# A change to a kernel

A Trainium2 kernel in raw Bass. Each change is traced through the code before it is run; then its result is given, and at the end why.

## The inputs

From the reference program:

~~~python
kernel_name = 'mk_flamingo_gated_d2_seqx_r8_7cd373'
~~~

The reference program's inputs, by name, type and shape:

~~~text
x: float32 [4, 256, 256]
ctx_512: float32 [4, 256, 64]
g_xattn: float32 [2]
g_ffn: float32 [2]
L0_xattn_q_norm_w: float32 [256]
L0_xattn_k_norm_w: float32 [64]
L0_xattn_w_out: float32 [256, 256]
L0_ffn_w1: float32 [1024, 256]
L0_ffn_b1: float32 [1024]
L0_ffn_w2: float32 [256, 1024]
L0_ffn_b2: float32 [256]
L1_xattn_Wq: float32 [2048, 256]
L1_xattn_w_kc_q: float32 [16, 128, 192]
L1_xattn_w_kc_kv: float32 [16, 128, 64]
L1_xattn_W_qr: float32 [16, 192, 64]
L1_xattn_W_kr: float32 [16, 64, 64]
L1_xattn_Wo: float32 [256, 2048]
L1_ffn_router_w: float32 [64, 256]
L1_ffn_gate_up_proj: float32 [64, 128, 256]
L1_ffn_down_proj: float32 [64, 256, 64]
L1_ffn_shared_gate_w: float32 [64, 256]
L1_ffn_shared_up_w: float32 [64, 256]
L1_ffn_shared_down_w: float32 [256, 64]
L1_ffn_shared_expert_gate_w: float32 [1, 256]
~~~

## The kernel

This version passes the check below. Parts that the changes do not touch are left out, as marked.

~~~python
from contextlib import ExitStack
import numpy as np
import concourse.bass as bass
from concourse import mybir
ALU = mybir.AluOpType
ACT = mybir.ActivationFunctionType
AX = mybir.AxisListType
F32 = mybir.dt.float32
F32R = mybir.dt.float32r
BF16 = mybir.dt.bfloat16
P = 128
SEQS, T, D = 4, 256, 256
TILES = SEQS * T // P
TOK = SEQS * T
DC = 64
KD = D // P
# ... lines 17 to 20 left out
QH, HD = 16, 16
# ... lines 22 to 28 left out
LH, LK, LQ, LR = 16, 128, 192, 64
HP = LH // 2
FCH = 2 * LQ // P
QUERY_UNITS = ((), (), (), (0, 1), (2,), (3, 4), (5,), ())
E, EI, TOPK = 64, 64, 8
EP = E // 2
EW = KD * 2 * P + D
TB = 2
BLK = TOK // TB
# ... lines 38 to 42 left out
    at, out = 0, {}
# ... lines 44 to 47 left out
def shape_constants():
# ... lines 49 to 52 left out
        at, w = tabs[name]
# ... lines 54 to 75 left out
    cos, sin = np.cos(aq), np.sin(aq)
# ... lines 77 to 80 left out
def pair_order(a):
    half = LQ // 2
    lo, hi = (a[:, n * half:(n + 1) * half].reshape((LQ,) + a.shape[2:]) for n in range(2))
    return np.stack([lo[:P], hi[:P], np.concatenate([lo[P:], hi[P:]])])
class OwnSteps:
    def __init__(self, eng, sem, per_round):
        self.eng, self.sem, self.per_round = eng, sem, per_round
        self.base, self.n = 0, 0
    def round(self, r):
        assert self.n in (0, self.per_round), self.n
        self.base, self.n = r * self.per_round, 0
    def __call__(self, ins):
        self.n += 1
        ins.then_inc(self.sem, 1)
        self.eng.wait_ge(self.sem, self.base + self.n)
    def done(self):
        assert self.n == self.per_round, (self.n, self.per_round)
def flamingo_program(nc, x, ctx, consts, params, woutT, w1T, w2T, wq, wkcq, wqr, wkr, wkckv, woT,
# ... lines 99 to 101 left out
    with ExitStack() as stack:
        room = [stack]
        def sb(name, shape, dt=F32):
            return room[0].enter_context(nc.sbuf_tensor(name, shape, dt))
        def sem(name):
            return stack.enter_context(nc.semaphore(name))
        pair_bank = [stack.enter_context(nc.psum_tensor(f"pair_bank{i}", [P, 2, 512], F32)) for i in range(4)]
        bank = [pair_bank[i // 2][:, i % 2, :] for i in range(8)]
# ... lines 110 to 117 left out
        var_eps = sb("var_eps", [P, TILES])
        rstd = sb("rstd", [P, TILES])
        xn = sb("xn", [P, TILES, D])
# ... lines 121 to 124 left out
            return c_sb[:, at:at + w]
        def param(name):
# ... lines 127 to 141 stand in the diff
        kn = sb("kn", [P, TILES, DC])
        kr = sb("kr", [P, TILES, DC])
        ktmp = sb("ktmp", [P, TILES, DC])
# ... lines 145 to 185 left out
        hscale = [sb(f"hscale{k}", [P, 1]) for k in range(2)]
        hdeq = [sb(f"hdeq{k}", [P, 1]) for k in range(2)]
# ... lines 188 to 194 stand in the diff
        wsg_sb = sb("wsg_sb", [P, KD, P])
        zeros_bf = sb("zeros_bf", [P, BLK], BF16)
        e_raw = [sb(f"e_raw{k}", [P, EW]) for k in range(2)]
        room[0] = ExitStack()
        gq = sb("gq", [P, KD, FCH, P])
        gq_hi = sb("gq_hi", [P, KD, FCH, P], F32R)
# ... lines 201 to 209 stand in the diff
        ctxT = sb("ctxT", [P, HP * TOK])
# ... lines 211 to 216 stand in the diff
        top8 = sb("top8", [P, TILES, TOPK])
        chosen = sb("chosen", [P, TILES, E])
# ... lines 219 to 240 left out
        silu_done, sgate_done, up_used, act_ready = sem("silu_done"), sem("sgate_done"), sem("up_used"), sem("act_ready")
        act_hi_ready, act_lo_ready, down_done = sem("act_hi_ready"), sem("act_lo_ready"), sem("down_done")
# ... lines 243 to 261 stand in the diff
        w_abs_ready = sem("w_abs_ready")
        w_sum_ready = sem("w_sum_ready")
# ... lines 264 to 273 left out
        y_ready, x2_done = sem("y_ready"), sem("x2_done")
# ... lines 275 to 307 left out
        def _(sp):
            sp.dma_start(x_sb[:], x.rearrange("(i p) d -> p i d", p=P)).then_inc(x_in, 16)
            sp.dma_start(ctx_sb[:], ctx.rearrange("(i p) d -> p i d", p=P)).then_inc(ctx_in, 16)
            sp.dma_start(par[:], params).then_inc(par_in, 16)
            sp.dma_start(c_sb[:], consts).then_inc(c_in, 16)
            sp.dma_start(w1_raw[:], w1T.rearrange("p k n -> p (k n)")).then_inc(w1_in, 16)
            sp.dma_start(w2_raw[:], w2T.rearrange("p k n -> p (k n)")).then_inc(w2_in, 16)
            sp.dma_start(wout_sb[:], woutT).then_inc(wout_in, 16)
            def latent_weights(hp, first):
# ... lines 317 to 334 stand in the diff
                    latent_weights(hp, False)
            if STOP >= 4:
                sp.wait_ge(x2_done, TILES)
                sp.dma_start(router_sb[:], routerT).then_inc(router_in, 16)
                sp.dma_start(wsg_sb[:], wsg).then_inc(router_in, 16)
                for n in range(2):
                    sp.dma_start(e_raw[n][:], experts[n]).then_inc(e_in[n], 16)
                with sp.Fori(0, EP // 2 - 1) as i:
                    for k in range(2):
                        n = 2 * i + 2 + k
                        sp.wait_ge(e_lo_ready, n - 1)
                        sp.dma_start(e_raw[k][:], experts[bass.ds(n, 1)].rearrange("o p w -> p (o w)")).then_inc(e_in[k], 16)
                sp.wait_ge(e_lo_ready, EP - 1)
                sp.dma_start(e_raw[0][:], experts[EP]).then_inc(e_in[0], 16)
                for b in range(SEQS):
                    sp.wait_ge(x4_done, b + 1)
                    rows = out[b * T:(b + 1) * T, :].rearrange("(i p) d -> p i d", p=P)
                    sp.dma_start(rows, x_sb[:, 2 * b:2 * b + 2, :]).then_inc(stored, 16)
                sp.wait_ge(stored, 16 * SEQS)
            if STOP == 3:
                sp.wait_ge(x3_done, TILES)
            if STOP == 1:
                sp.wait_ge(x1_done, SEQS)
# ... lines 358 to 362 left out
        def attention_a_pool(g):
# ... lines 364 to 371 left out
            def repeat_keys(b):
# ... lines 373 to 377 left out
                for i in range(2):
                    src = kr[:, bass.ds(2 * b + i, 1), :].rearrange("p o (g d) -> p (o g) d", d=HD)
# ... lines 380 to 382 left out
            def pads(b, c, first):
# ... lines 384 to 393 left out
                for kt in range(2):
                    src = ctx_sb[:, bass.ds(2 * b + kt, 1), 2 * c * HD:2 * (c + 1) * HD]
                    src = src.rearrange("p o (g d) -> p (o g) d", d=HD).unsqueeze(2).broadcast_to([P, 2, 4, HD])
                    dst = vflat[c][kt].rearrange("p (g n) e -> p g n e", g=2)[:, :, :, 0:HD]
                    last = nc.gpsimd.tensor_copy(dst, src)
                last.then_inc(vpad_ready, 1)
            def ternary_weights():
                g.wait_ge(w_scale_ready, 1)
                own = OwnSteps(g, pool_w, 4)
                for n, (w, q) in enumerate(((w1_raw, w1q), (w2_raw, w2q))):
                    own(nc.gpsimd.tensor_scalar(w[:], w[:], w_scale[:, n:n + 1], ROUND, ALU.mult, ALU.add))
                    own(nc.gpsimd.tensor_scalar(w[:], w[:], ROUND + 1, ROUND - 1, ALU.min, ALU.max))
                    nc.gpsimd.tensor_scalar(q[:].rearrange("p k n -> p (k n)"), w[:], -ROUND, 1.0,
                                            ALU.add, ALU.mult).then_inc(wq_ready, 1)
# ... lines 408 to 412 left out
            with g.Fori(0, SEQS - 1) as b:
                repeat_keys(b + 1)
                for c in range(CHUNKS):
# ... lines 416 to 442 stand in the diff
                nc.gpsimd.tensor_tensor(gq_lo[:], gq[:], gq_hi[:].bitcast(F32), ALU.subtract).then_inc(gq_lo_ready, 1)
            def rope(p, n):
                for part, after in ((slice(0, 2), 2), (slice(2, 3), 3)):
# ... lines 446 to 451 stand in the diff
            with g.Fori(1, HP) as p:
# ... lines 453 to 455 left out
        def experts_pool(g):
            def low_weights(n, k):
                g.wait_ge(e_hi_ready, n + 1)
                nc.gpsimd.tensor_tensor(e_lo[k][:], e_raw[k][:], e_hi[k][:].bitcast(F32), ALU.subtract).then_inc(e_lo_ready, 1)
            def low_act(t, k):
# ... lines 461 to 463 left out
                nc.gpsimd.tensor_tensor(act_lo[k][:], act_w[k][:], act_hi[k][:].bitcast(F32), ALU.subtract).then_inc(act_lo_ready, 1)
            g.wait_ge(x2_done, TILES)
# ... lines 466 to 502 left out
        def attention_a_act(act):
            def evacuate_qk(b, c, first):
                act.wait_ge(qkT_ready, CHUNKS * b + c + 1)
                if not first:
                    act.wait_ge(scores_ready, PAIRS * (b - 1) + 4 * (c + 1))
                    act.wait_ge(kpad_ready, CHUNKS * (b - 1) + c + 1)
                nc.scalar.copy(qT[c][:], bank[6][:, 0:T])
                nc.scalar.copy(kT[c][:], bank[6][:, T:2 * T]).then_inc(qkT_sb, 1)
            def exps(b, s, early):
                act.wait_ge(negmax_ready, PAIRS * b + s + 1)
                if not early:
                    act.wait_ge(pT_ready, 2 * (PAIRS * b + s - 3))
                for j in range(2):
                    for k, lo, hi in ((j, P, 3 * P), (2 + j, 0, P)):
                        last = nc.scalar.activation(probs[s % 4][:, j, lo:hi], pair_bank[s % 2][:, j, lo:hi], ACT.Exp,
                                                    bias=negmax[s % 4][:, k:k + 1], accum_out=psums[s % 4][:, k:k + 1])
                last.then_inc(exp_done, 1)
# ... lines 520 to 558 left out
        def mlp_act(act):
            act.wait_ge(b_var, 1)
            nc.scalar.activation(rstd[:], var_eps[:], ACT.Sqrt).then_inc(b_root, 1)
            for n in range(2):
                act.wait_ge(aT_ready, n + 1)
                src = bank[6 + n].bitcast(BF16).rearrange("p (k t) -> p k t", k=KD)
# ... lines 565 to 572 left out
            def evacuate(t, k):
                act.wait_ge(hqT_ready, t + 1)
                if not (isinstance(t, int) and t < 2):
                    act.wait_ge(y_ready, t - 1)
                nc.scalar.copy(hqT[k][:], bank[4].bitcast(BF16).rearrange("p (c t) -> p c t", c=HK)).then_inc(hqT_sb, 1)
# ... lines 578 to 589 left out
        def experts_act(act):
# ... lines 591 to 594 left out
            def select(n, k):
                src = const("expertsel")[:, bass.ds(2 * (n - 1), 2)].unsqueeze(2).broadcast_to([P, 2, EI])
# ... lines 597 to 618 left out
            for n in range(TB):
                act.wait_ge(combT_ready, n + 1)
                nc.scalar.copy(combT[:, n * BLK:(n + 1) * BLK], bank[n]).then_inc(combT_sb, 1)
# ... lines 622 to 637 left out
            for n in range(KD * TB):
# ... lines 639 to 652 stand in the diff
                cut = P - half
                for dk in range(KD):
                    src = bank[6 + dk][:, 0:2 * LQ].rearrange("p (j s e) -> p j s e", j=2, s=2)
                    nc.scalar.copy(gq[:, dk, 0:2, 0:half], src[:, 0])
                    nc.scalar.copy(gq[:, dk, 0:2, half:P], src[:, 1, :, 0:cut])
                    last = nc.scalar.copy(gq[:, dk, 2, :].rearrange("p (s e) -> p s e", s=2), src[:, 1, :, cut:half])
                last.then_inc(gq_sb, 1)
                act.wait_ge(gq_sb, p + 1)
                nc.scalar.copy(gq_hi[:], gq[:]).then_inc(gq_hi_ready, 1)
# ... lines 662 to 679 stand in the diff
                if not early:
                    act.wait_ge(lpT_ready, n - 3)
                for i in range(2):
                    last = nc.scalar.activation(lprobs[u % 4][:, i, :], bank[u % 2][:, i * T:(i + 1) * T], ACT.Exp,
                                                bias=lneg[u % 4][:, i:i + 1], accum_out=lsum[u % 4][:, i:i + 1])
# ... lines 685 to 720 stand in the diff
            if STOP >= 2:
# ... lines 722 to 726 left out
        def attention_a_pe(pe):
# ... lines 728 to 741 left out
            def scores(b, s, early):
                c, h = s // 4, 2 * (s % 4)
                if s % 4 == 0:
                    pe.wait_ge(qkT_sb, CHUNKS * b + c + 1)
                    pe.wait_ge(kpad_ready, CHUNKS * b + c + 1)
                if not early:
                    pe.wait_ge(exp_done, PAIRS * b + s - 1)
                for j in range(2):
                    dst = pair_bank[s % 2][:, j]
                    nc.tensor.matmul(dst[:, 0:3 * P], ident_bf[:], mask[:], start=True, stop=False)
                    nc.tensor.matmul(dst[:, 0:P], qT[c][:, 0:P], kpad[c][:, h + j, 0:P], start=False, stop=False)
                    last = nc.tensor.matmul(dst[:, P:3 * P], qT[c][:, P:2 * P], kpad[c][:, h + j, :],
                                            start=False, stop=True)
                last.then_inc(scores_ready, 1)
            def turn_probs(b, s, first):
                pe.wait_ge(probs_ready, PAIRS * b + s + 1)
                for j in range(2):
                    if not (first and s == 0):
                        pe.wait_ge((pT_sb_dve, pT_sb_act)[j], PAIRS * b + s)
                    dst, src = bank[4 + j], probs[s % 4][:, j]
                    nc.tensor.transpose(dst[:, 0:P], src[:, 0:P], ident)
                    nc.tensor.transpose(dst[:, P:2 * P], src[:, P:2 * P], ident)
                    nc.tensor.transpose(dst[:, 2 * P:3 * P], src[:, 2 * P:3 * P], ident).then_inc(pT_ready, 1)
            def values(b, s, first):
# ... lines 766 to 776 left out
                for j in range(2):
                    h = 2 * (s % 4) + j
                    cols = slice(h * P, (h + 1) * P)
# ... lines 780 to 864 left out
        def experts_pe(pe):
            pe.wait_ge(xd_ready, 1)
            for n in range(KD * TB):
                k, half = n // 2, n % 2
# ... lines 869 to 883 left out
            def gate(n, blk, ek):
                t = 2 * n + blk
                early = isinstance(t, int) and t < 2
                cols = slice(blk * BLK, (blk + 1) * BLK)
# ... lines 888 to 896 left out
            def up(n, blk, ek):
                t = 2 * n + blk
                cols = slice(blk * BLK, (blk + 1) * BLK)
# ... lines 900 to 937 left out
            pe.wait_ge(combT_sb, TB)
# ... lines 939 to 950 left out
            for b in range(SEQS):
                blk = b // 2
                pe.wait_ge(acc_sb, KD * TB if blk else KD * TB - 1)
                for i in range(2):
                    for f in range(KD):
                        at = (2 * b + i) * P
# ... lines 957 to 981 stand in the diff
                        last = nc.tensor.matmul(bank[6 + dk][:, j * LQ:(j + 1) * LQ], wq_sb[:, j, dk * P:(dk + 1) * P],
                                                wkcq_sb[:, j, :], start=True, stop=True)
                last.then_inc(gq_ready, 1)
# ... lines 985 to 1008 stand in the diff
                    for m, (w, h) in enumerate(((gq_hi, hT_hi), (gq_lo, hT_hi), (gq_hi, hT_lo))):
                        last = nc.tensor.matmul(bank[6 + v % 2], w[:, dk, f, :], h[:, dk, cols],
                                                start=(dk == 0 and m == 0), stop=(dk == KD - 1 and m == 2))
# ... lines 1012 to 1103 stand in the diff
            for i in range(TILES):
                if i >= 4:
                    pe.wait_ge(x3_done, i - 3)
                for hp in range(HP):
                    last = nc.tensor.matmul(bank[i % 4][:, 0:D], ctxT[:, hp * TOK + i * P:hp * TOK + (i + 1) * P],
                                            mout[:, hp * D:(hp + 1) * D], start=(hp == 0), stop=(hp == HP - 1))
# ... lines 1110 to 1202 left out
            def normalise(b, s):
                dve.wait_ge(exp_done, PAIRS * b + s + 1)
                soft(nc.vector.reciprocal(pinv[s % 4][:], psums[s % 4][:]))
                for j in range(2):
                    nc.vector.tensor_scalar(probs[s % 4][:, j, P:3 * P], probs[s % 4][:, j, P:3 * P],
                                            pinv[s % 4][:, j:j + 1], None, ALU.mult)
                for j in range(2):
                    last = nc.vector.tensor_scalar(probs[s % 4][:, j, 0:P], probs[s % 4][:, j, 0:P],
                                                   pinv[s % 4][:, 2 + j:3 + j], None, ALU.mult)
                last.then_inc(probs_ready, 1)
# ... lines 1213 to 1323 left out
        def experts_dve(dve):
            dve.wait_ge(c_stats, TILES)
            own = OwnSteps(dve, dve_d, 3)
# ... lines 1327 to 1350 left out
            nc.vector.tensor_tensor(comb2[:, :, E:2 * E].bitcast(F32R), comb[:], comb2[:, :, 0:E],
                                    ALU.subtract).then_inc(comb_ready, 1)
            link.done()
            def weigh(t, k, weights, ready, count):
                dve.wait_ge(silu_done, t + 1)
                dve.wait_ge(up_ready, t + 1)
                nc.vector.tensor_tensor(act_u[:], silu[k][:], bank[5], ALU.mult).then_inc(up_used, 1)
# ... lines 1358 to 1361 left out
                nc.vector.tensor_tensor(act_w[k][:], act_u[:], weights, ALU.mult).then_inc(act_ready, 1)
# ... lines 1363 to 1372 left out
            for b in range(SEQS):
                dve.wait_ge(y_turned, b + 1)
                xs = x_sb[:, 2 * b:2 * b + 2, :].rearrange("p i d -> p (i d)")
# ... lines 1376 to 1387 stand in the diff
            def turn(p, v, first):
                n, f = v // FCH, v % FCH
                dve.wait_ge(lq_ready, 6 * p + v + 1)
                if f == 0 and not first:
                    dve.wait_ge(qr_done, TB * (p - 1) + n + 1)
                by_seq = lambda a: a.rearrange("p (b t) -> p b t", b=2)
                src = by_seq(bank[6 + v % 2])
                def times(dst, table, rows, to):
                    shape = [rows.stop - rows.start, 2, T]
# ... lines 1397 to 1406 left out
            def maxima(hp, u):
                dve.wait_ge(ls_ready, 2 * SEQS * hp + u + 1)
                nc.vector.tensor_reduce(lneg[u % 4][:], bank[u % 2].rearrange("p (i k) -> p i k", i=2), AX.X,
                                        ALU.max, negate=True).then_inc(lneg_ready, 1)
            def normalise(hp, u):
                dve.wait_ge(lexp_done, 2 * SEQS * hp + u + 1)
                soft(nc.vector.reciprocal(linv[u % 4][:], lsum[u % 4][:]))
                for i in range(2):
# ... lines 1415 to 1426 stand in the diff
                    maxima(hp, u)
# ... lines 1428 to 1445 stand in the diff
                                               in1=x_sb[:, i, :], op0=ALU.mult, op1=ALU.add).then_inc(x3_done, 1)
                dve.wait_ge(x3_done, i + 1)
# ... lines 1448 to 1457 left out
def laid_out(i):
    f = {k: np.ascontiguousarray(v) for k, v in i.items()}
    c = np.ascontiguousarray
    def rows(*vs):
        return c(np.broadcast_to(np.concatenate([v.reshape(-1) for v in vs])[None], (P, sum(v.size for v in vs))))
    wqr = f["L1_xattn_W_qr"]
# ... lines 1464 to 1471 stand in the diff
    gu = np.concatenate([shared, gu], 0).transpose(0, 4, 2, 1, 3).reshape(EP + 1, KD, P, 2, P)
    gu = gu.transpose(0, 2, 1, 3, 4)
    dn = f["L1_ffn_down_proj"].reshape(EP, 2, D, EI)
    sdn = np.zeros((1, 2, D, EI), dn.dtype)
    sdn[0, 0] = f["L1_ffn_shared_down_w"]
    dn = np.concatenate([sdn, dn], 0).transpose(0, 1, 3, 2).reshape(EP + 1, P, D)
    kmaj = lambda w: c(w.T.reshape(-1, P, w.shape[0]).transpose(1, 0, 2))
    return {
        "x": f["x"].reshape(TOK, D), "ctx": f["ctx_512"].reshape(TOK, DC),
        "consts": shape_constants(),
# ... lines 1482 to 1492 stand in the diff
    }
# ... lines 1494 to 1504 left out
~~~

## The check

Each version is built for the chip and then run in the instruction-level simulator with its race detector on. The run must end, and the outputs must be finite and agree with the reference within bounds. A version can fail by a data race, a semaphore race, a deadlock, NaN or inf, wrong values, a read of memory that it has not written, or a refusal by the build. The simulator fills memory that was never written with NaN and refuses most reads of bytes that still belong to an earlier tile. The race detector takes semaphore waits and drains, with what follows from them, as order. Queue order serves between TensorE's matmuls and transposes, except in the row-tile case below; on another engine it does not order a compute instruction's write after an earlier compute instruction's read, whatever the distance. It also counts as data races, when nothing orders them, two engines on one PSUM bank and 32-partition quadrant, reads included; two matmuls from different row tiles of one tiling mode into one bank and quadrant; and two Pool instructions in which different Q7 cores both read or both write the same 16 partitions, the cores being counted from each operand's start partition. A wait on an engine's compute instruction covers its earlier compute instructions. Most reads of SBUF or PSUM bytes last written under another tensor's name are refused, padding included.

## Change 1, to the kernel above

~~~diff
--- before.py
+++ after.py
@@ -127,15 +127,13 @@
             at, w = pars[name]
             return par[:, at:at + w]
         ident = const("ident")
-        kvr = sb("kvr", [P, TILES, 3 * DC])
-        kvT = sb("kvT", [P, TOK])
+        kv_both = sb("kv_both", [P, TILES, 2, DC])
         wq_sb = sb("wq_sb", [P, 2, D])
         wkcq_sb = sb("wkcq_sb", [P, 2, LQ])
-        wqr_sb = sb("wqr_sb", [P, FCH, P])
-        wkr_sb = sb("wkr_sb", [P, 2, LR])
+        wqrT_sb = sb("wqrT_sb", [P, FCH * P])
+        wkrT_sb = sb("wkrT_sb", [P, P])
         wkckv_sb = sb("wkckv_sb", [P, 2, DC])
         woT_sb = sb("woT_sb", [P, 2, D])
-        krT = [[sb(f"krT{e}{j}", [P, TOK]) for j in range(2)] for e in range(2)]
         w_mean = sb("w_mean", [P, 2])
         room[0] = ExitStack()
         kvtmp = sb("kvtmp", [P, TILES, DC])
@@ -188,7 +186,6 @@
         yb = [sb(f"yb{k}", [P, D]) for k in range(2)]
         room[0].close()
         room[0] = stack
-        hT = sb("hT", [P, KD, TOK])
         hT_hi = sb("hT_hi", [P, KD, TOK], F32R)
         hT_lo = sb("hT_lo", [P, KD, TOK], F32R)
         router_sb = sb("router_sb", [P, KD, E])
@@ -201,9 +198,16 @@
         gq_lo = sb("gq_lo", [P, KD, FCH, P], F32R)
         own_cos = [sb(f"own_cos{n}", [P, FCH, BLK]) for n in range(TB)]
         partner_sin = [sb(f"partner_sin{n}", [P, FCH, BLK]) for n in range(TB)]
-        qrT = [sb(f"qrT{e}", [P, TOK]) for e in range(2)]
+        qk = sb("qk", [P, FCH, P])
+        kv_both_hi = sb("kv_both_hi", [P, TILES, P], F32R)
+        kv_both_lo = sb("kv_both_lo", [P, TILES, P], F32R)
+        keys_hi = sb("keys_hi", [P, SEQS, 2, T], F32R)
+        keys_lo = sb("keys_lo", [P, SEQS, 2, T], F32R)
+        q_hi = sb("q_hi", [P, TOK], F32R)
+        q_lo = sb("q_lo", [P, TOK], F32R)
         lprobs = [sb(f"lprobs{k}", [P, 2, T]) for k in range(4)]
-        lprobsT = [sb(f"lprobsT{k}", [P, 2, T]) for k in range(2)]
+        pT_hi = [sb(f"pT_hi{k}", [P, 2, 2, T], F32R) for k in range(2)]
+        pT_lo = [sb(f"pT_lo{k}", [P, 2, 2, T], F32R) for k in range(2)]
         lneg = [sb(f"lneg{k}", [P, 2]) for k in range(4)]
         lsum = [sb(f"lsum{k}", [P, 2]) for k in range(4)]
         linv = [sb(f"linv{k}", [P, 2]) for k in range(4)]
@@ -211,6 +215,7 @@
         mout = sb("mout", [P, HP * D])
         room[0].close()
         room[0] = stack
+        hT = sb("hT", [P, KD, TOK])
         logits = sb("logits", [P, TILES, E])
         rmax = sb("rmax", [P, TILES])
         rexp = sb("rexp", [P, TILES, E])
@@ -243,19 +248,20 @@
         acc_sb, y_turned, x4_done = sem("acc_sb"), sem("y_turned"), sem("x4_done")
         wq_in, wkcq_in, wqr_in = sem("wq_in"), sem("wkcq_in"), sem("wqr_in")
         wkr_in, wkckv_in, woT_in = sem("wkr_in"), sem("wkckv_in"), sem("woT_in")
-        kv_own, kvr_ready, kvT_ready, kvT_sb = sem("kv_own"), sem("kvr_ready"), sem("kvT_ready"), sem("kvT_sb")
+        kv_own, kv_ready, kv_split = sem("kv_own"), sem("kv_ready"), sem("kv_split")
+        keysT_ready, keys_hi_ready, keys_lo_ready, keys_zero = (
+            sem("keysT_ready"), sem("keys_hi_ready"), sem("keys_lo_ready"), sem("keys_zero"))
         c_var, c_root, dve_c, xn_ready = sem("c_var"), sem("c_root"), sem("dve_c"), sem("xn_ready")
-        hT_ready, hT_sb = sem("hT_ready"), sem("hT_sb")
+        hT_ready, hT_hi_ready, hT_lo_ready = sem("hT_ready"), sem("hT_hi_ready"), sem("hT_lo_ready")
         gq_ready, gq_sb = sem("gq_ready"), sem("gq_sb")
         mout_ready, mout_sb = sem("mout_ready"), sem("mout_sb")
-        kr_done, krT_sb = sem("kr_done"), sem("krT_sb")
+        qk_ready, qk_sb = sem("qk_ready"), sem("qk_sb")
         gq_hi_ready, gq_lo_ready = sem("gq_hi_ready"), sem("gq_lo_ready")
-        hTc_split = sem("hTc_split")
         lq_ready, lq_turned, roped = sem("lq_ready"), sem("lq_turned"), sem("roped")
-        qr_done, qrT_sb = sem("qr_done"), sem("qrT_sb")
+        qr_done, q_hi_ready, q_lo_ready = sem("qr_done"), sem("q_hi_ready"), sem("q_lo_ready")
         ls_ready, lneg_ready, lexp_done, lprobs_ready = sem("ls_ready"), sem("lneg_ready"), sem("lexp_done"), sem("lprobs_ready")
-        lpT_ready, lpT_sb, lpv_done, ctxT_sb = sem("lpT_ready"), sem("lpT_sb"), sem("lpv_done"), sem("ctxT_sb")
-        dve_l, lpv_half = sem("dve_l"), sem("lpv_half")
+        lpT_ready, pT_hi_ready, pT_lo_ready = sem("lpT_ready"), sem("pT_hi_ready"), sem("pT_lo_ready")
+        lpv_done, ctxT_sb, dve_l = sem("lpv_done"), sem("ctxT_sb"), sem("dve_l")
         x3_ready, x3_done = sem("x3_ready"), sem("x3_done")
         b_stats, c_stats = sem("b_stats"), sem("c_stats")
         w1_in, w2_in = sem("w1_in"), sem("w2_in")
@@ -317,18 +323,14 @@
                 def load(dst, src, arrived, used, count):
                     if not first:
                         sp.wait_ge(used, hp * count)
-                    a = src[bass.ds(hp, 1)].rearrange("o p a b -> p (o a) b")
-                    sp.dma_start(dst[:], a).then_inc(arrived, 16)
+                    a = src[bass.ds(hp, 1)].rearrange("o p w -> p (o w)")
+                    sp.dma_start(dst[:].rearrange("p a b -> p (a b)") if len(dst.shape) == 3 else dst[:], a).then_inc(arrived, 16)
                 load(wq_sb, wq, wq_in, gq_ready, 1)
                 load(wkcq_sb, wkcq, wkcq_in, gq_ready, 1)
                 load(wkckv_sb, wkckv, wkckv_in, mout_ready, 1)
                 load(woT_sb, woT, woT_in, mout_ready, 1)
-                if not first:
-                    sp.wait_ge(kr_done, TB * hp)
-                sp.dma_start(wkr_sb[0:DC], wkr[bass.ds(hp, 1)].rearrange("o p a b -> p (o a) b")).then_inc(wkr_in, 16)
-                if not first:
-                    sp.wait_ge(qr_done, TB * hp)
-                sp.dma_start(wqr_sb[:], wqr[bass.ds(hp, 1)].rearrange("o p c r -> p (o c) r")).then_inc(wqr_in, 16)
+                load(wkrT_sb, wkr, wkr_in, qk_ready, 1)
+                load(wqrT_sb, wqr, wqr_in, qk_ready, 1)
             if STOP >= 3:
                 latent_weights(0, True)
                 with sp.Fori(1, HP) as hp:
@@ -416,27 +418,19 @@
                     pads(b + 1, c, False)
         def latent_kv_pool(g):
             own = OwnSteps(g, kv_own, 4)
-            own(nc.gpsimd.memset(kvr[:], 0.0))
-            nc.gpsimd.memset(wkr_sb[DC:P], 0.0).then_inc(kvr_ready, 1)
-            g.wait_ge(kvr_ready, 1)
-            nc.gpsimd.memset(kvT[DC:P], 0.0).then_inc(kvr_ready, 1)
-            g.wait_ge(kvr_ready, 2)
-            for e in range(2):
-                for j, rows in enumerate((slice(LR, P), slice(0, LR))):
-                    nc.gpsimd.memset(krT[e][j][rows], 0.0).then_inc(kvr_ready, 1)
-                    g.wait_ge(kvr_ready, 3 + 2 * e + j)
-            g.wait_ge(kvr_ready, 6)
             half = DC // 2
             cos = const("cosk").rearrange("p (i d) -> p i d", d=DC).unsqueeze(1).broadcast_to([P, SEQS, 2, DC])
             sin = const("sink").rearrange("p (i d) -> p i d", d=DC)
             c4 = ctx_sb[:].rearrange("p (b i) d -> p b i d", i=2)
             t4 = kvtmp[:].rearrange("p (b i) d -> p b i d", i=2)
+            kv4 = kv_both[:, :, 0, :].rearrange("p (b i) d -> p b i d", i=2)
             for lo, other in ((0, half), (half, 0)):
                 own(nc.gpsimd.tensor_tensor(t4[:, :, :, lo:lo + half], c4[:, :, :, other:other + half],
                                             sin[:, :, lo:lo + half].unsqueeze(1).broadcast_to([P, SEQS, 2, half]), ALU.mult))
-            mid = kvr[:].rearrange("p (b i) e -> p b i e", i=2)[:, :, :, DC:2 * DC]
-            own(nc.gpsimd.tensor_tensor(mid, c4, cos, ALU.mult))
-            nc.gpsimd.tensor_tensor(mid, mid, t4, ALU.add).then_inc(kvr_ready, 1)
+            own(nc.gpsimd.tensor_tensor(kv4, c4, cos, ALU.mult))
+            own(nc.gpsimd.tensor_tensor(kv4, kv4, t4, ALU.add))
+            own.done()
+            nc.gpsimd.tensor_copy(kv_both[:, :, 1, :], kv_both[:, :, 0, :]).then_inc(kv_ready, 1)
         def latent_pool(g):
             def low_gq(p):
                 g.wait_ge(gq_hi_ready, p + 1)
@@ -446,6 +440,16 @@
                     g.wait_ge(lq_turned, 6 * p + 3 * n + after)
                     nc.gpsimd.tensor_tensor(own_cos[n][:, part], own_cos[n][:, part], partner_sin[n][:, part],
                                             ALU.add).then_inc(roped, 1)
+            g.wait_ge(x2_done, TILES)
+            for n in range(4):
+                keys, j = (keys_hi, keys_lo)[n // 2], n % 2
+                rows = (slice(DC, P), slice(0, DC))[j]
+                nc.gpsimd.memset(keys[rows, :, j, :].bitcast(F32), 0.0).then_inc(keys_zero, 1)
+                g.wait_ge(keys_zero, n + 1)
+            kv = kv_both[:].rearrange("p i j d -> p i (j d)")
+            nc.gpsimd.tensor_copy(kv_both_hi[:], kv).then_inc(kv_split, 1)
+            g.wait_ge(kv_split, 1)
+            nc.gpsimd.tensor_tensor(kv_both_lo[:], kv, kv_both_hi[:].bitcast(F32), ALU.subtract).then_inc(kv_split, 1)
             low_gq(0)
             rope(0, 0)
             rope(0, 1)
@@ -639,14 +643,6 @@
                 nc.scalar.activation(hT[:, n // 2, (n % 2) * BLK:(n % 2 + 1) * BLK], bank[n], ACT.Copy,
                                      scale=tg[:, 3:4]).then_inc(acc_sb, 1)
         def latent_act(act):
-            act.wait_ge(c_var, 1)
-            nc.scalar.activation(rstd[:], var_eps[:], ACT.Sqrt).then_inc(c_root, 1)
-            act.wait_ge(kvT_ready, 1)
-            nc.scalar.copy(kvT[0:DC, 0:BLK], bank[0][0:DC, :])
-            nc.scalar.copy(kvT[0:DC, BLK:TOK], bank[1][0:DC, :]).then_inc(kvT_sb, 1)
-            for n in range(KD * TB):
-                act.wait_ge(hT_ready, n + 1)
-                nc.scalar.copy(hT[:, n // 2, (n % 2) * BLK:(n % 2 + 1) * BLK], bank[4 + n]).then_inc(hT_sb, 1)
             def evacuate_gq(p):
                 act.wait_ge(gq_ready, p + 1)
                 half = LQ // 2
@@ -662,18 +658,19 @@
             def evacuate_mout(p):
                 act.wait_ge(mout_ready, p + 1)
                 nc.scalar.copy(mout[:, bass.ds(p * D, D)], bank[5][:, 0:D]).then_inc(mout_sb, 1)
-            def evacuate_keys(p, e, first):
-                act.wait_ge(kr_done, TB * (p + 1))
-                if not first:
-                    act.wait_ge(ls_ready, 2 * SEQS * (p - 1))
-                for n in range(TB):
-                    for j in range(2):
-                        rows = slice(j * LR, (j + 1) * LR)
-                        last = nc.scalar.copy(krT[e][j][rows, n * BLK:(n + 1) * BLK], bank[6 + n][rows, :])
-                last.then_inc(krT_sb, 1)
-            def evacuate_queries(p, n, e):
+            def evacuate_qk(p):
+                act.wait_ge(qk_ready, p + 1)
+                nc.scalar.copy(qk[:], bank[6][:, 0:FCH * P].rearrange("p (c d) -> p c d", c=FCH)).then_inc(qk_sb, 1)
+            def high_queries(p, n):
                 act.wait_ge(qr_done, TB * p + n + 1)
-                nc.scalar.copy(qrT[e][:, n * BLK:(n + 1) * BLK], bank[5]).then_inc(qrT_sb, 1)
+                nc.scalar.copy(q_hi[:, n * BLK:(n + 1) * BLK], bank[5]).then_inc(q_hi_ready, 1)
+            def high_probs(hp, u, first):
+                b, i = u // 2, u % 2
+                act.wait_ge(lpT_ready, 2 * SEQS * hp + u + 1)
+                if not (first and b < 2):
+                    act.wait_ge(lpv_done, SEQS * hp + b - 1)
+                nc.scalar.copy(pT_hi[b % 2][:, :, i, :], bank[2 + u % 2].rearrange("p (k t) -> p k t", k=2)
+                               ).then_inc(pT_hi_ready, 1)
             def exps(hp, u, early):
                 n = 2 * SEQS * hp + u
                 act.wait_ge(lneg_ready, n + 1)
@@ -685,36 +682,56 @@
                 last.then_inc(lexp_done, 1)
             def evacuate_ctx(hp, b):
                 act.wait_ge(lpv_done, SEQS * hp + b + 1)
-                nc.scalar.copy(ctxT[:, bass.ds(hp * TOK + b * T, T)], bank[4][:, 0:T]).then_inc(ctxT_sb, 1)
-            def pair(hp, e, first, last):
+                src = bank[4].rearrange("p (i j t) -> p i j t", i=2, j=2)
+                for j in range(2):
+                    rows = slice(j * DC, (j + 1) * DC)
+                    dst = ctxT[rows, bass.ds(hp * TOK + b * T, T)].rearrange("p (i t) -> p i t", i=2)
+                    last = nc.scalar.copy(dst, src[rows, :, j, :])
+                last.then_inc(ctxT_sb, 1)
+            def pair(hp, first, last):
                 for u in range(2 * SEQS):
-                    if u == 5 or u == 7:
+                    exps(hp, u, first and u < 4)
+                    if u >= 2:
+                        high_probs(hp, u - 2, first)
+                    if u in (5, 7):
                         evacuate_ctx(hp, (u - 5) // 2)
-                    exps(hp, u, first and u < 4)
-                    if u == 0 and not last:
+                    if last:
+                        continue
+                    if u == 0:
                         evacuate_gq(hp + 1)
-                    if u == 1 and not last:
-                        evacuate_keys(hp + 1, 1 - e, first)
-                    if u == 2 and not last:
+                    if u == 1:
+                        evacuate_qk(hp + 1)
+                    if u == 2:
                         evacuate_mout(hp + 1)
-                    if u == 7 and not last:
-                        evacuate_queries(hp + 1, 0, 1 - e)
+                    if u == 7:
+                        high_queries(hp + 1, 0)
+                high_probs(hp, 6, first)
+                high_probs(hp, 7, first)
                 evacuate_ctx(hp, 2)
                 if not last:
-                    evacuate_queries(hp + 1, 1, 1 - e)
+                    high_queries(hp + 1, 1)
                 evacuate_ctx(hp, 3)
             evacuate_gq(0)
+            for n in range(TB):
+                act.wait_ge(keysT_ready, n + 1)
+                for j in range(2):
+                    rows = slice(j * DC, (j + 1) * DC)
+                    last = nc.scalar.copy(keys_hi[rows, 2 * n:2 * n + 2, j, :],
+                                          bank[4 + n][rows].rearrange("p (b t) -> p b t", b=2))
+                last.then_inc(keys_hi_ready, 1)
+            evacuate_qk(0)
+            act.wait_ge(c_var, 1)
+            nc.scalar.activation(rstd[:], var_eps[:], ACT.Sqrt).then_inc(c_root, 1)
+            for n in range(KD * TB):
+                act.wait_ge(hT_ready, n + 1)
+                nc.scalar.copy(hT_hi[:, n % 2, (n // 2) * BLK:(n // 2 + 1) * BLK], bank[n]).then_inc(hT_hi_ready, 1)
             evacuate_mout(0)
-            evacuate_keys(0, 0, True)
-            evacuate_queries(0, 0, 0)
-            evacuate_queries(0, 1, 0)
-            pair(0, 0, True, False)
-            pair(1, 1, False, False)
-            with act.Fori(1, HP // 2 - 1) as i:
-                for e in range(2):
-                    pair(2 * i + e, e, False, False)
-            pair(HP - 2, 0, False, False)
-            pair(HP - 1, 1, False, True)
+            high_queries(0, 0)
+            high_queries(0, 1)
+            pair(0, True, False)
+            with act.Fori(1, HP - 1) as hp:
+                pair(hp, False, False)
+            pair(HP - 1, False, True)
         @block.scalar
         def _(act):
             attention_a_act(act)
@@ -957,25 +974,10 @@
                         last = nc.tensor.transpose(bank[4 + b][:, i * D + f * P:i * D + (f + 1) * P], hT[:, f, at:at + P], ident)
                 last.then_inc(y_turned, 1)
         def latent_pe(pe):
-            pe.wait_ge(x2_done, TILES)
-            pe.wait_ge(kvr_ready, 7)
-            for i in range(TILES):
-                last = nc.tensor.transpose(bank[i // 4][0:DC, (i % 4) * P:(i % 4 + 1) * P], kvr[:, i, DC:2 * DC], ident)
-            last.then_inc(kvT_ready, 1)
-            pe.wait_ge(xn_ready, 1)
-            for n in range(KD * TB):
-                k, half = n // 2, n % 2
-                for i in range(4):
-                    last = nc.tensor.transpose(bank[4 + n][:, i * P:(i + 1) * P],
-                                               xn[:, 4 * half + i, k * P:(k + 1) * P], ident)
-                last.then_inc(hT_ready, 1)
-            pe.wait_ge(kvT_sb, 1)
             def fold_queries(p, first):
                 pe.wait_ge(wq_in, 16 * p + 16)
                 pe.wait_ge(wkcq_in, 16 * p + 16)
-                if first:
-                    pe.wait_ge(hT_sb, KD * TB)
-                else:
+                if not first:
                     pe.wait_ge(lq_turned, 6 * p)
                 for dk in range(KD):
                     for j in range(2):
@@ -985,24 +987,28 @@
             def fold_output(p, first):
                 pe.wait_ge(wkckv_in, 16 * p + 16)
                 pe.wait_ge(woT_in, 16 * p + 16)
-                if not first:
-                    pe.wait_ge(qrT_sb, TB * p)
+                if first:
+                    pe.wait_ge(keys_lo_ready, 1)
+                else:
+                    pe.wait_ge(q_lo_ready, TB * p)
                 for j in range(2):
                     last = nc.tensor.matmul(bank[5][j * DC:(j + 1) * DC, 0:D], wkckv_sb[:, j, :], woT_sb[:, j, :],
                                             start=True, stop=True)
                 last.then_inc(mout_ready, 1)
-            def keys(p):
+            def fold_keys(p):
+                pe.wait_ge(wqr_in, 16 * p + 16)
                 pe.wait_ge(wkr_in, 16 * p + 16)
                 pe.wait_ge(gq_sb, p + 1)
-                for n in range(TB):
-                    nc.tensor.matmul(bank[6 + n], wkr_sb[:].rearrange("p j r -> p (j r)"), kvT[:, n * BLK:(n + 1) * BLK],
-                                     start=True, stop=True).then_inc(kr_done, 1)
+                for f in range(FCH):
+                    last = nc.tensor.matmul(bank[6][:, f * P:(f + 1) * P], wqrT_sb[:, f * P:(f + 1) * P], wkrT_sb[:],
+                                            start=True, stop=True)
+                last.then_inc(qk_ready, 1)
             def queries(p, v):
                 n, f = v // FCH, v % FCH
                 cols = slice(n * BLK, (n + 1) * BLK)
                 if v == 0:
                     pe.wait_ge(gq_lo_ready, p + 1)
-                    pe.wait_ge(krT_sb, p + 1)
+                    pe.wait_ge(qk_sb, p + 1)
                 if v >= 2:
                     pe.wait_ge(lq_turned, 6 * p + v - 1)
                 for dk in range(KD):
@@ -1012,92 +1018,99 @@
                 last.then_inc(lq_ready, 1)
             def reduced(p, n):
                 if n == 0:
-                    pe.wait_ge(wqr_in, 16 * p + 16)
                     pe.wait_ge(mout_sb, p + 1)
                 else:
-                    pe.wait_ge(qrT_sb, TB * p + 1)
+                    pe.wait_ge(q_lo_ready, TB * p + 1)
                 pe.wait_ge(roped, 2 * (TB * p + n + 1))
                 for f in range(FCH):
-                    last = nc.tensor.matmul(bank[5], wqr_sb[:, f, :], own_cos[n][:, f, :],
+                    last = nc.tensor.matmul(bank[5], qk[:, f, :], own_cos[n][:, f, :],
                                             start=(f == 0), stop=(f == FCH - 1))
                 last.then_inc(qr_done, 1)
-            def scores(hp, u, e, early):
-                b, j = u // 2, u % 2
-                if u == 0:
-                    pe.wait_ge(krT_sb, hp + 1)
+            def scores(hp, u, early):
+                b = u // 2
                 if u % SEQS == 0:
-                    pe.wait_ge(qrT_sb, TB * hp + u // SEQS + 1)
+                    pe.wait_ge(q_lo_ready, TB * hp + u // SEQS + 1)
                 if not early:
                     pe.wait_ge(lexp_done, 2 * SEQS * hp + u - 1)
-                for i in range(2):
-                    last = nc.tensor.matmul(bank[u % 2][:, i * T:(i + 1) * T], qrT[e][:, (2 * b + i) * P:(2 * b + i + 1) * P],
-                                            krT[e][j][:, b * T:(b + 1) * T], start=True, stop=True)
+                cols = slice(u * P, (u + 1) * P)
+                for m, (q, k) in enumerate(((q_hi, keys_hi), (q_lo, keys_hi), (q_hi, keys_lo))):
+                    last = nc.tensor.matmul(bank[u % 2], q[:, cols], k[:, b].rearrange("p j t -> p (j t)"),
+                                            start=(m == 0), stop=(m == 2))
                 last.then_inc(ls_ready, 1)
             def turn_probs(hp, u, early):
                 pe.wait_ge(lprobs_ready, 2 * SEQS * hp + u + 1)
                 if not early:
-                    pe.wait_ge(lpT_sb, 2 * SEQS * hp + u - 1)
+                    pe.wait_ge(pT_lo_ready, 2 * SEQS * hp + u - 1)
                 for kt in range(2):
-                    for i in range(2):
-                        last = nc.tensor.transpose(bank[2 + u % 2][:, kt * T + i * P:kt * T + (i + 1) * P],
-                                                   lprobs[u % 4][:, i, kt * P:(kt + 1) * P], ident)
+                    for j in range(2):
+                        last = nc.tensor.transpose(bank[2 + u % 2][:, kt * T + j * P:kt * T + (j + 1) * P],
+                                                   lprobs[u % 4][:, j, kt * P:(kt + 1) * P], ident)
                 last.then_inc(lpT_ready, 1)
-            def values(hp, u, early):
-                b, j = u // 2, u % 2
-                pe.wait_ge(lpT_sb, 2 * SEQS * hp + u + 1)
-                if j == 0 and not early:
+            def values(hp, b, first):
+                pe.wait_ge(pT_lo_ready, 2 * SEQS * hp + 2 * b + 2)
+                if not (first and b == 0):
                     pe.wait_ge(ctxT_sb, SEQS * hp + b)
-                lo = (1 - j) * DC
                 for kt in range(2):
-                    last = nc.tensor.matmul(bank[4][:, 0:T], kvr[:, 2 * b + kt, lo:lo + P], lprobsT[u % 2][:, kt, :],
-                                            start=(j == 0 and kt == 0), stop=(j == 1 and kt == 1))
-                if j == 1:
-                    last.then_inc(lpv_done, 1)
-                else:
-                    last.then_inc(lpv_half, 1)
-            def pair(hp, e, first, last):
+                    for m, (kv, p) in enumerate(((kv_both_hi, pT_hi), (kv_both_lo, pT_hi), (kv_both_hi, pT_lo))):
+                        last = nc.tensor.matmul(bank[4], kv[:, 2 * b + kt, :], p[b % 2][:, kt].rearrange("p i t -> p (i t)"),
+                                                start=(kt == 0 and m == 0), stop=(kt == 1 and m == 2))
+                last.then_inc(lpv_done, 1)
+            def pair(hp, first, last):
                 n, p = 2 * SEQS, hp + 1
                 for u in range(n):
-                    scores(hp, u, e, first and u < 2)
+                    scores(hp, u, first and u < 2)
                     if u >= 2:
                         turn_probs(hp, u - 2, first and u < 4)
-                    if u >= 3:
-                        values(hp, u - 3, first and u == 3)
+                    if u in (4, 6):
+                        values(hp, u // 2 - 2, first)
                     if last:
                         continue
                     if u == 0:
                         fold_queries(p, False)
                     if u == 1:
-                        keys(p)
+                        fold_keys(p)
                     if u == 2:
                         fold_output(p, False)
                     for v in QUERY_UNITS[u]:
                         queries(p, v)
                     if u == 6:
                         reduced(p, 0)
-                turn_probs(hp, n - 2, False)
-                values(hp, n - 3, False)
+                turn_probs(hp, 6, False)
+                values(hp, 2, False)
+                turn_probs(hp, 7, False)
                 if not last:
                     reduced(p, 1)
-                turn_probs(hp, n - 1, False)
-                values(hp, n - 2, False)
-                values(hp, n - 1, False)
+                values(hp, 3, False)
+            pe.wait_ge(x2_done, TILES)
             fold_queries(0, True)
+            pe.wait_ge(kv_ready, 1)
+            for n in range(TB):
+                for i in range(4):
+                    last = nc.tensor.transpose(bank[4 + n][:, i * P:(i + 1) * P],
+                                               kv_both[:, 4 * n + i].rearrange("p j d -> p (j d)"), ident)
+                last.then_inc(keysT_ready, 1)
+            fold_keys(0)
+            pe.wait_ge(xn_ready, 1)
+            for n in range(KD * TB):
+                half, k = n // 2, n % 2
+                for i in range(4):
+                    last = nc.tensor.transpose(bank[n][:, i * P:(i + 1) * P],
+                                               xn[:, 4 * half + i, k * P:(k + 1) * P], ident)
+                last.then_inc(hT_ready, 1)
             fold_output(0, True)
-            keys(0)
-            pe.wait_ge(hTc_split, 1)
             for v in range(2 * FCH):
+                if v % FCH == 0:
+                    pe.wait_ge(hT_lo_ready, v // FCH * KD + KD)
                 queries(0, v)
                 if v == 4:
                     reduced(0, 0)
             reduced(0, 1)
-            pair(0, 0, True, False)
-            pair(1, 1, False, False)
-            with pe.Fori(1, HP // 2 - 1) as i:
-                for e in range(2):
-                    pair(2 * i + e, e, False, False)
-            pair(HP - 2, 0, False, False)
-            pair(HP - 1, 1, False, True)
+            pe.wait_ge(keys_zero, 4)
+            pe.wait_ge(kv_split, 2)
+            pair(0, True, False)
+            with pe.Fori(1, HP - 1) as hp:
+                pair(hp, False, False)
+            pair(HP - 1, False, True)
             pe.wait_ge(ctxT_sb, SEQS * HP)
             pe.wait_ge(mout_sb, HP)
             pe.wait_ge(lexp_done, 2 * SEQS * HP)
@@ -1376,12 +1389,21 @@
                 nc.vector.tensor_tensor(xs, bank[4 + b], xs, ALU.add).then_inc(x4_done, 1)
         def latent_dve(dve):
             dve.wait_ge(b_stats, TILES)
-            own = OwnSteps(dve, dve_c, 3)
+            own = OwnSteps(dve, dve_c, 2)
             layer_norm(dve, own, c_var, c_root, xn_ready)
-            dve.wait_ge(hT_sb, KD * TB)
-            own(nc.vector.tensor_copy(hT_hi[:], hT[:]))
-            nc.vector.tensor_tensor(hT_lo[:], hT[:], hT_hi[:].bitcast(F32), ALU.subtract).then_inc(hTc_split, 1)
             own.done()
+            dve.wait_ge(keys_hi_ready, TB)
+            for n in range(TB):
+                for j in range(2):
+                    rows = slice(j * DC, (j + 1) * DC)
+                    to = (rows, slice(2 * n, 2 * n + 2), j)
+                    last = nc.vector.tensor_tensor(keys_lo[to], bank[4 + n][rows].rearrange("p (b t) -> p b t", b=2),
+                                                   keys_hi[to].bitcast(F32), ALU.subtract)
+            last.then_inc(keys_lo_ready, 1)
+            for n in range(KD * TB):
+                dve.wait_ge(hT_hi_ready, n + 1)
+                to = (slice(0, P), n % 2, slice(n // 2 * BLK, (n // 2 + 1) * BLK))
+                nc.vector.tensor_tensor(hT_lo[to], bank[n], hT_hi[to].bitcast(F32), ALU.subtract).then_inc(hT_lo_ready, 1)
             soft = OwnSteps(dve, dve_l, 2 * SEQS)
             cos = const("cosq").rearrange("p (c t) -> p c t", c=FCH)
             sin = const("sinq").rearrange("p (c t) -> p c t", c=FCH)
@@ -1415,12 +1437,17 @@
                     last = nc.vector.tensor_scalar(lprobs[u % 4][:, i, :], lprobs[u % 4][:, i, :],
                                                    linv[u % 4][:, i:i + 1], None, ALU.mult)
                 last.then_inc(lprobs_ready, 1)
-            def evacuate(hp, u, first):
-                dve.wait_ge(lpT_ready, 2 * SEQS * hp + u + 1)
-                if not (first and u < 2):
-                    dve.wait_ge((lpv_half, lpv_done)[u % 2], SEQS * hp + u // 2)
-                nc.vector.tensor_copy(lprobsT[u % 2][:].rearrange("p k t -> p (k t)"), bank[2 + u % 2]).then_inc(lpT_sb, 1)
-            def pair(hp, first, last):
+            def low_probs(hp, u):
+                b, i = u // 2, u % 2
+                dve.wait_ge(pT_hi_ready, 2 * SEQS * hp + u + 1)
+                nc.vector.tensor_tensor(pT_lo[b % 2][:, :, i, :], bank[2 + u % 2].rearrange("p (k t) -> p k t", k=2),
+                                        pT_hi[b % 2][:, :, i, :].bitcast(F32), ALU.subtract).then_inc(pT_lo_ready, 1)
+            def low_queries(p, n):
+                dve.wait_ge(q_hi_ready, TB * p + n + 1)
+                cols = slice(n * BLK, (n + 1) * BLK)
+                nc.vector.tensor_tensor(q_lo[:, cols], bank[5], q_hi[:, cols].bitcast(F32),
+                                        ALU.subtract).then_inc(q_lo_ready, 1)
+            def pair(hp, last):
                 soft.round(hp)
                 n = 2 * SEQS
                 for u in range(n):
@@ -1428,18 +1455,26 @@
                     if u >= 1:
                         normalise(hp, u - 1)
                     if u >= 2:
-                        evacuate(hp, u - 2, first)
-                    for v in () if last else QUERY_UNITS[u]:
+                        low_probs(hp, u - 2)
+                    if last:
+                        continue
+                    for v in QUERY_UNITS[u]:
                         turn(hp + 1, v, False)
-                normalise(hp, n - 1)
-                evacuate(hp, n - 2, first)
-                evacuate(hp, n - 1, first)
+                    if u == 7:
+                        low_queries(hp + 1, 0)
+                normalise(hp, 7)
+                low_probs(hp, 6)
+                low_probs(hp, 7)
+                if not last:
+                    low_queries(hp + 1, 1)
             for v in range(2 * FCH):
                 turn(0, v, True)
-            pair(0, True, False)
+            low_queries(0, 0)
+            low_queries(0, 1)
+            pair(0, False)
             with dve.Fori(1, HP - 1) as hp:
-                pair(hp, False, False)
-            pair(HP - 1, False, True)
+                pair(hp, False)
+            pair(HP - 1, True)
             for i in range(TILES):
                 dve.wait_ge(x3_ready, i + 1)
                 nc.vector.scalar_tensor_tensor(out=x_sb[:, i, :], in0=bank[i % 4][:, 0:D], scalar=tg[:, 1:2],
@@ -1464,8 +1499,10 @@
     both = np.zeros((HP, 2, LQ, P), wqr.dtype)
     for j in range(2):
         both[:, j, :, j * LR:(j + 1) * LR] = wqr[j::2]
-    wqr2 = np.stack([pair_order(w) for w in both]).transpose(0, 2, 1, 3)
-    wkr = f["L1_xattn_W_kr"].reshape(HP, 2, DC, LR).transpose(0, 2, 1, 3)
+    wqrT = np.stack([pair_order(w) for w in both]).transpose(0, 3, 1, 2)
+    wkrT = np.zeros((HP, 2, LR, 2, DC), wqr.dtype)
+    for j in range(2):
+        wkrT[:, j, :, j] = f["L1_xattn_W_kr"][j::2].transpose(0, 2, 1)
     gu = f["L1_ffn_gate_up_proj"].reshape(EP, 2, 2, EI, D)
     shared = np.zeros((1, 2, 2, EI, D), gu.dtype)
     shared[0, 0, 0], shared[0, 0, 1] = f["L1_ffn_shared_gate_w"], f["L1_ffn_shared_up_w"]
@@ -1482,11 +1519,11 @@
         "params": rows(f["g_xattn"], f["g_ffn"], f["L0_xattn_q_norm_w"], f["L0_xattn_k_norm_w"],
                        f["L0_ffn_b1"], f["L0_ffn_b2"]),
         "woutT": kmaj(f["L0_xattn_w_out"]), "w1T": kmaj(f["L0_ffn_w1"]), "w2T": kmaj(f["L0_ffn_w2"]),
-        "wq": c(f["L1_xattn_Wq"].reshape(HP, 2, LK, D).transpose(0, 2, 1, 3)),
-        "wkcq": c(f["L1_xattn_w_kc_q"].reshape(HP, 2, LK, LQ).transpose(0, 2, 1, 3)),
-        "wqr": c(wqr2), "wkr": c(wkr),
-        "wkckv": c(f["L1_xattn_w_kc_kv"].reshape(HP, 2, LK, DC).transpose(0, 2, 1, 3)),
-        "woT": c(f["L1_xattn_Wo"].T.reshape(HP, 2, LK, D).transpose(0, 2, 1, 3)),
+        "wq": c(f["L1_xattn_Wq"].reshape(HP, 2, LK, D).transpose(0, 2, 1, 3).reshape(HP, LK, -1)),
+        "wkcq": c(f["L1_xattn_w_kc_q"].reshape(HP, 2, LK, LQ).transpose(0, 2, 1, 3).reshape(HP, LK, -1)),
+        "wqr": c(wqrT.reshape(HP, P, FCH * P)), "wkr": c(wkrT.reshape(HP, P, P)),
+        "wkckv": c(f["L1_xattn_w_kc_kv"].reshape(HP, 2, LK, DC).transpose(0, 2, 1, 3).reshape(HP, LK, -1)),
+        "woT": c(f["L1_xattn_Wo"].T.reshape(HP, 2, LK, D).transpose(0, 2, 1, 3).reshape(HP, LK, -1)),
         "routerT": kmaj(f["L1_ffn_router_w"]),
         "wsg": c(np.broadcast_to(f["L1_ffn_shared_expert_gate_w"].reshape(KD, P).T[:, :, None], (P, KD, P))),
         "experts": c(np.concatenate([gu.reshape(EP + 1, P, EW - D), dn], 2)),
~~~

### Trace

1. Inventory of the diff, in order.
 - Tensors: kvr, kvT, wqr_sb, wkr_sb, krT, qrT and lprobsT go. kv_both, wqrT_sb, wkrT_sb, qk, kv_both_hi/lo, keys_hi/lo, q_hi/lo and pT_hi/lo arrive. hT moves to the last room.
 - Semaphores: kv_ready, kv_split, keysT/keys_hi/keys_lo, keys_zero, hT_hi/lo, qk, q_hi/lo and pT_hi/lo.
 - SP: flat weight loads; wkr and wqr are released by qk_ready.
 - Pool: key RoPE goes into kv_both; four memsets of keys and the kv split follow x2_done.
 - ACT, PE, DVE: new setup, folded query-key weights (bank 6), scores (banks 0 and 1), probabilities (2 and 3), values (4), queries (5).
 - Host: wqrT, wkrT and flat weight layouts.

2. Space. Persistent tensors lose 6144+4096+16384+8192 bytes and gain 4096, a net −30720. The latent room loses 12288 and gains 1536+8192+16384+8192+16384=50688, a net +38400. Its peak rises by 7680 bytes. The consts and params widths are left out, so the total cannot be formed.

3. Does the host layout match? `pair_order` gives (3,128,P) per pair. The transpose `(0, 3, 1, 2)` gives (HP, jr, 3, l), so `wqrT_sb` supplies K=jr and M=l. `wkrT[:, j, :, j]` is block diagonal over (r, d). Thus `qk` is [l, f, (j d)], and `reduced` yields [(j d), token]. `keys` holds head j's key only on rows j*64 to j*64+63, so one 512-column score holds both heads. The algebra agrees.

4. Probabilities: `turn_probs` writes [key, kt, j, token]. `high_probs` places it at `pT_hi[b % 2][:, :, i, :]`. `values` emits (i, j, t) into bank 4 with d duplicated on both halves. `evacuate_ctx` takes rows j*64 with `src[rows, :, j, :]`. The indices match.

5. Setup order on banks. Keys go to banks 4 and 5. `fold_output(0, True)` writes bank 5 after `keys_lo_ready, 1`, which closes both ACT's and DVE's reads. Banks 0 to 3 hold hT. The wait at v=3 is `hT_lo_ready` >= 4, so scores(0,0) and the later transposes follow DVE's last read. Bank 6: `fold_keys` waits gq_sb, and `queries(0,0)` waits qk_sb 1. `reduced(0,1)` waits q_lo_ready 1. DVE issues that after turn(0,5), whose matmuls precede `reduced(0,1)` on PE. No cycle.

6. Middle trip, hp=3. scores(0) waits lexp_done 23, which is unit 6 of pair 2, the last user of bank 0. values(0) waits pT_lo_ready 26 and ctxT_sb 12. high_probs for b=2 waits lpv_done 13, which is values(0), the last user of slot 0. At u=7 high_queries(4,0) overwrites q_hi columns 0 to 511. It waits qr_done 9, which PE increments after scores 0 to 6. high_queries(4,1) waits for the matmuls after scores(7). q_lo follows q_hi. These rewrites are ordered.

7. Deadlock at the pair's end. values(2) needs pT_lo of unit 5, and DVE reaches it before low_queries(hp+1,0). That needs ACT's high_queries at u=7, fed by PE at u=6. turn_probs(7) needs normalise(7), which follows. values(3) needs ctxT_sb 4hp+3; ACT does evacuate_ctx(2) after high_probs(7), and neither needs values(3). Last pair: the `last` branches drop on all engines together. SP at hp=1 waits mout_ready 1 and qk_ready 1, both made before pair 0.

8. Counts. `OwnSteps(dve, dve_c, 2)` drops the one removed own call. On Pool, kv_own gets two rotations, one multiply and one add, which is 4, and `own.done()` agrees.

9. Pool reads of kv_both. The last write is `nc.gpsimd.tensor_copy(kv_both[:, :, 1, :], ...).then_inc(kv_ready, 1)`. The later split reads it after `g.wait_ge(keys_zero, n + 1)` with n=3. A wait on an engine's compute instruction covers its earlier compute instructions, so this read-after-write closes.

10. Is the first memset itself ordered after that copy? It is `nc.gpsimd.memset(keys[rows, :, j, :]...)` with n=0 and rows 64 to 127. By the check's counting, cores run from the operand's start partition, so cores 0 to 3 write partitions 64 to 127. The kv_both copy starts at partition 0, so cores 4 to 7 write those same partitions. The Trainium skill's GPSIMD page says consecutive Pool instructions are no barrier between Q7 cores and that a wait on the producer's completion semaphore is needed. The check counts different cores both writing one 16-partition group as a race; different tensor names do not remove that condition.

11. Which wait could intervene? Pool does not wait on kv_ready; the printed waiter is PE, `pe.wait_ge(kv_ready, 1)`. The only printed wait between is `g.wait_ge(x2_done, TILES)`. x2_done comes from the dense MLP path; kv_both feeds only the latent stage, and PE takes kv_ready after its own x2_done wait. So that chain need not contain the copy.

12. Could later Pool work, carried by x2_done, cover it? The block's call order is left out. `latent_kv_pool` shows no wait for ctx or consts before reading ctx_sb, while `attention_a_pool` reads ctx_sb in `pads`. That suggests attention precedes it on Pool. No Pool stage for the MLP appears among the printed definitions, and ternary_weights is nested in attention. The copy then stands directly before latent_pool's memset.

13. Contrast with the removed block. The kvr memset was an `own` step, waited on before `memset(wkr_sb[DC:P])`. Each half-partition memset had its wait, and `g.wait_ge(kvr_ready, 6)` came before full-width work on other tensors. The new code waits after each half-width memset, but has none on kv_ready before the first one. The transition into shifted cores is open.

14. Other legality. Pool operands are all SBUF. DVE's new subtractions take one PSUM and one SBUF input, on equal rows. The zero memsets write F32R tensors through an F32 view; the Trainium skill does not say whether a builder objects, so this stays a smaller doubt. hT's first visible write in the experts stage precedes its y transposes.

15. Weighing: dataflow, banks and counters close. The open pair is the kv_both copy against the n=0 keys memset on partitions 64 to 127, unordered for a detector that follows waits, however long the MLP takes. It is met before any latent result. The left-out call order and the F32R view are the remaining doubts. The forecast is a data race between Q7 cores.

Verdict before the run: it fails with a data race (chance of passing: 27 in 100).

### Result

The version passed the check.

## Why change 1 passed

A near version failed with a data race:

~~~text
RaceCondition: Serialization hazard (Pool instruction with Q7 core 0 writing SBUF partitions 64-79 then Pool instruction with Q7 core 4 writing SBUF partitions 64-79): the earlier instruction is Pool instruction #64 and engine Pool is only synchronized with Pool instructions through #61 when the current instruction issues; two Q7 cores both reading, or both writing, the same 16 SBUF partitions at the same time can corrupt data and hang the Pool engine (seen on trn2 hardware). Make the Pool engine wait for the earlier instruction's completion before it issues the current one.
Earlier instruction:
[cut]
~~~

From that version to this one:

~~~diff
--- before.py
+++ after.py
@@ -442,9 +442,9 @@
                                             ALU.add).then_inc(roped, 1)
             g.wait_ge(x2_done, TILES)
-            zeros = (keys_hi, keys_lo)
-            for keys in zeros:
-                for j, rows in enumerate((slice(LR, P), slice(0, LR))):
-                    last = nc.gpsimd.memset(keys[rows, :, j, :].bitcast(F32), 0.0)
-            last.then_inc(keys_zero, 1)
+            for n in range(4):
+                keys, j = (keys_hi, keys_lo)[n // 2], n % 2
+                rows = (slice(DC, P), slice(0, DC))[j]
+                nc.gpsimd.memset(keys[rows, :, j, :].bitcast(F32), 0.0).then_inc(keys_zero, 1)
+                g.wait_ge(keys_zero, n + 1)
             kv = kv_both[:].rearrange("p i j d -> p i (j d)")
             nc.gpsimd.tensor_copy(kv_both_hi[:], kv).then_inc(kv_split, 1)
@@ -1106,5 +1106,5 @@
                     reduced(0, 0)
             reduced(0, 1)
-            pe.wait_ge(keys_zero, 1)
+            pe.wait_ge(keys_zero, 4)
             pe.wait_ge(kv_split, 2)
             pair(0, True, False)
~~~

The easiest place to break is the step from half-width memsets to full-width Pool copies. With `rows` 64 to 127, cores are counted from partition 64, so core 0 writes partitions 64-79. In `nc.gpsimd.tensor_copy(kv_both_hi[:], kv)` the operand starts at 0, and core 4 writes them.

The near version put no Pool wait between its four memsets and that copy; only `last.then_inc(keys_zero, 1)` existed, for PE. Its message fits exactly: core 0, then core 4, on 64-79. The message does not name the pair. Likely #64 is a memset of rows 64 to 127 and the current instruction is that copy.

In the passing version each memset increments `keys_zero` and `g.wait_ge(keys_zero, n + 1)` follows, so at n=3 all four are complete before the copy. PE's count moves from 1 to 4 to match. That copy and the subtraction after it are separated by `g.wait_ge(kv_split, 1)`.

The deciding rule is in the message: two cores writing one 16-partition group need a wait on the earlier instruction's completion. The GPSIMD page of the Trainium skill likewise denies that consecutive Pool instructions are a barrier.

The earlier `kv_both` copy was ordered before the first memset, since neither run stopped there; the printed lines do not show which chain of waits does it.

On a chip. No chip run of this version is shown, and a pass in the simulator leaves that open.

The trace in hindsight. Steps 11 and 12 went wrong. Step 12 ends "The copy then stands directly before latent_pool's memset", placing the `kv_ready` copy there although the call order is left out. Step 11's "need not contain the copy" shows only that PE's printed `kv_ready` wait comes too late; it does not show that no other order exists. Steps 13 and 15 then treated an undecided pair as unordered. The printed lines left that order unsettled, and the finding should have been held as a doubt.

What the printed code did show is the pair that matters: `g.wait_ge(keys_zero, n + 1)` sits inside the loop, between every memset and the next Pool instruction, the full-width copy included. Step 13 noted the waits but did not draw that conclusion, and gave its weight to the transition before the loop. The core arithmetic in step 10 is sound: a full-width write and a write from partition 64 do use different cores. The passing version does not have the race the trace named. The byte sums of step 2 and the semaphore values of steps 5, 6 and 8 recount correctly.

To carry over. When Pool writes that start at partition 64 are followed by full-width Pool writes, check for a Pool wait on the completion of the former before the latter, even if the tensors differ. Where the call order is not printed, keep the pair open instead of declaring it a race.
